# A change to a kernel

A Trainium2 kernel in raw Bass. Each change is traced through the code before it is run; then its result is given, and at the end why.

## The inputs

From the reference program:

~~~python
kernel_name = 'mk_seq_postln_d2_jaxref_r8_f533c4'
~~~

The reference program's inputs, by name, type and shape:

~~~text
L0_attn_hidden_states: float32 [4, 1024, 128]
L0_attn_W_in: float32 [128, 772]
L0_attn_conv_w: float32 [512, 4]
L0_attn_conv_b: float32 [512]
L0_attn_dt_bias: float32 [4]
L0_attn_A_log: float32 [4]
L0_attn_D: float32 [4]
L0_attn_rms_w: float32 [256]
L0_attn_W_out: float32 [256, 128]
L0_attn_ln_g: float32 [128]
L0_attn_ln_b: float32 [128]
L0_ffn_norm1_w: float32 [128]
L0_ffn_norm2_w: float32 [128]
L0_ffn_Wq: float32 [128, 128]
L0_ffn_Wdkv: float32 [64, 128]
L0_ffn_Wuk: float32 [128, 64]
L0_ffn_Wuv: float32 [128, 64]
L0_ffn_Wo: float32 [128, 128]
L0_ffn_ln_g: float32 [64]
L0_ffn_ln_b: float32 [64]
L0_ffn_gate_w: float32 [4, 128]
L0_ffn_gate_b: float32 [4]
L0_ffn_W1: float32 [4, 512, 128]
L0_ffn_b1: float32 [4, 512]
L0_ffn_W2: float32 [4, 128, 512]
L0_ffn_b2: float32 [4, 128]
L1_attn_Wq: float32 [128, 128]
L1_attn_bq: float32 [128]
L1_attn_Wk: float32 [128, 128]
L1_attn_bk: float32 [128]
L1_attn_Wv: float32 [128, 128]
L1_attn_bv: float32 [128]
L1_attn_Wo: float32 [128, 128]
L1_attn_bo: float32 [128]
L1_ffn_W_fc: float32 [512, 128]
L1_ffn_ln_w: float32 [512]
L1_ffn_ln_b: float32 [512]
L1_ffn_W_proj: float32 [128, 512]
~~~

## The kernel

This version passes the check below. Parts that the changes do not touch are left out, as marked.

~~~python
from contextlib import ExitStack
import numpy as np
import concourse.bass as bass
from concourse import mybir
F32 = mybir.dt.float32
BF16 = mybir.dt.bfloat16
I32 = mybir.dt.int32
ACT = mybir.ActivationFunctionType
ALU = mybir.AluOpType
AX = mybir.AxisListType
P = 128
BATCH, SEQ, DM = 4, 1024, 128
TOK = BATCH * SEQ
TILES = TOK // P
TPB = SEQ // P
G = 4
W = G * P
DIN, NST, NH, HD, TAPS = 256, 128, 4, 64, 4
NBLK = (DIN + 2 * NST) // P
ZB = DIN // P
EPS_RMS, EPS_LN = 1e-5, 1e-5
AH, AD, LAT, NE, HID = 16, 8, 64, 4, 512
EPS_RMS2 = 1e-6
SPLITS = 3
SROWS = SPLITS * SPLITS * AD
SHIFT_ROW = 96
MASKED = -1e30
# ... lines 28 to 34 stand in the diff
        self.eng, self.sem, self.start, self.before, self.per = eng, sem, start, start + step * per, per
        self.count = 0
    def __call__(self, instruction):
        self.count += 1
        instruction.then_inc(self.sem, 1)
        self.eng.wait_ge(self.sem, self.before + self.count)
    def end(self):
        assert self.count == self.per, (self.count, self.per)
class Signals:
    def __init__(self, nc, ctx):
        self.nc, self.ctx = nc, ctx
        self.loaded, self.chain = self.new("loaded"), self.new("chain")
        self.loads = self.links = 0
        self.set_up = self.new("set_up")
    def new(self, name):
        return self.ctx.enter_context(self.nc.semaphore(name))
def start_free(eng, *sems):
    for s in sems:
        eng.sem_inc(s, FREE)
def inverse_root(eng, link, v, y, t, h):
    eng.tensor_scalar(h, v, -0.5, None, ALU.mult)
    link(eng.tensor_scalar(y.bitcast(I32), v.bitcast(I32), -0.5, MAGIC, ALU.mult, ALU.add))
    for _ in range(3):
        link(eng.tensor_tensor(t, y, y, ALU.mult))
        link(eng.tensor_tensor(t, t, h, ALU.mult))
        link(eng.scalar_tensor_tensor(out=y, in0=t, scalar=1.5, in1=y, op0=ALU.add, op1=ALU.mult))
ROOT_LINKS = 10
class NormScratch:
    def __init__(self, sb, name, n=G):
        self.st = sb(name + "_stats", [P, n, 6], F32)
        self.sum = sb(name + "_sum", [P, n], F32)
        self.dif = sb(name + "_dif", [P, n], F32)
        self.m2 = sb(name + "_m2", [P, n], F32)
        self.v = sb(name + "_var", [P, n], F32)
        self.y = sb(name + "_rstd", [P, n], F32)
        self.t = sb(name + "_t", [P, n], F32)
        self.h = sb(name + "_h", [P, n], F32)
        self.b = sb(name + "_shift", [P, n], F32)
NORM_LINKS = 4 + ROOT_LINKS + 2
def layer_norm(eng, link, s, src, dst, eps, width, n=G, done=None):
    for k in range(n):
        last = eng.bn_stats(s.st[:, k, :], src(k))
    link(last)
    norm_scales(eng, link, s, eps, width)
    for k in range(n):
        last = eng.tensor_scalar(dst(k), src(k), s.y[:, k:k + 1], s.b[:, k:k + 1], ALU.mult, ALU.add)
    if done is None:
        link(last)
    else:
        last.then_inc(done, 1)
def norm_scales(eng, link, s, eps, width):
    eng.tensor_tensor(s.sum[:, :], s.st[:, :, 1], s.st[:, :, 4], ALU.add)
    eng.tensor_tensor(s.dif[:, :], s.st[:, :, 1], s.st[:, :, 4], ALU.subtract)
    link(eng.scalar_tensor_tensor(out=s.m2[:, :], in0=s.st[:, :, 2], scalar=eps * width, in1=s.st[:, :, 5],
                                  op0=ALU.add, op1=ALU.add))
    link(eng.scalar_tensor_tensor(out=s.dif[:, :], in0=s.dif[:, :], scalar=0.25, in1=s.dif[:, :],
                                  op0=ALU.mult, op1=ALU.mult))
    link(eng.scalar_tensor_tensor(out=s.v[:, :], in0=s.m2[:, :], scalar=1.0 / width, in1=s.dif[:, :],
                                  op0=ALU.mult, op1=ALU.add))
    inverse_root(eng, link, s.v[:, :], s.y[:, :], s.t[:, :], s.h[:, :])
    link(eng.scalar_tensor_tensor(out=s.b[:, :], in0=s.sum[:, :], scalar=-0.5, in1=s.y[:, :],
                                  op0=ALU.mult, op1=ALU.mult))
def mamba(nc, signals, x_all, tri, past, ones, ident, d, stop):
    with ExitStack() as ctx:
        def sb(name, shape, dt=F32):
            return ctx.enter_context(nc.sbuf_tensor(name, shape, dt))
        def sem(name):
            return signals.new(name)
        ps = ctx.enter_context(nc.psum_tensor("mamba_psum", [P, 8, 512], F32))
# ... lines 104 to 112 left out
        xT = sb("xT", [P, TOK])
        xTb = xT[:, :].rearrange("p (b l) -> p b l", b=BATCH)
        w_in = sb("w_in", [P, 2 * DIN + 2 * NST + NH])
        conv_w = sb("conv_w", [P, NBLK, TAPS])
        conv_b = sb("conv_b", [P, NBLK])
        dcol = sb("dcol", [P, ZB])
        rms_w = sb("rms_w", [P, ZB])
        w_out = sb("w_out", [P, ZB, DM])
        dt_bias = sb("dt_bias", [P, NH])
        a_log = sb("a_log", [P, NH])
        ln_g = sb("ln_g", [P, DM])
        ln_b = sb("ln_b", [P, DM])
# ... lines 125 to 146 left out
        square = sb("square", [P, TILES])
        r = sb("r", [P, TILES])
        rv = sb("rv", [P, TILES])
        rt = sb("rt", [P, TILES])
        rh = sb("rh", [P, TILES])
# ... lines 152 to 157 stand in the diff
        dt_ready = sem("dt_ready")
        carry_sum = sem("carry_sum")
# ... lines 160 to 186 left out
        scales_ready = sem("scales_ready")
        act_chain = sem("mamba_act_chain")
# ... lines 189 to 214 stand in the diff
                def project(i, n):
                    col = DIN + n * P if n < NBLK else (n - NBLK) * P
# ... lines 217 to 289 left out
                with pe.Fori(0, TPB // 2 - 1) as m:
                    for p in range(2):
                        step(2 * m + p, p)
                step(TPB - 2, 0)
# ... lines 294 to 299 stand in the diff
                nc.scalar.activation(au[:, :, :], au[:, :, :], ACT.Exp, scale=-1.0).then_inc(act_chain, 1)
                act.wait_ge(act_chain, 1)
                nc.scalar.activation(au[:, :, :], au[:, :, :], ACT.Ln, bias=ones[:, 0:1]).then_inc(dt_act, 1)
# ... lines 303 to 319 left out
                def keep_tail():
                    nc.scalar.copy(pre[:, :, :, 0:TAPS - 1], pre[:, :, :, P:P + TAPS - 1]).then_inc(tail_kept, 1)
# ... lines 322 to 326 left out
                def step(i, p, more=True):
# ... lines 328 to 330 left out
                    nc.scalar.copy(btok[:, :, :].rearrange("p b n -> p (b n)"), btokp).then_inc(btok_ready, 1)
# ... lines 332 to 367 left out
                for k in range(TILES // 2, TILES):
                    nc.scalar.activation(x_all[:, k, :], h[:, k, :], ACT.Identity, bias=ns.b[:, k:k + 1],
                                         scale=ns.y[:, k:k + 1])
            @block.gpsimd
# ... lines 372 to 377 stand in the diff
                pool.wait_ge(carry_ready, 1)
                with pool.Fori(0, TPB) as i:
# ... lines 380 to 398 left out
            def _(dve):
                dve.wait_ge(loaded, ALL)
# ... lines 401 to 416 left out
                def convolve(i, link):
                    dve.wait_ge(tail_kept, i + 1)
                    dve.wait_ge(xbc_ready, FREE + 4 * i)
                    for pair in (0, 2):
                        for tap in range(TAPS):
                            for n in (pair, pair + 1):
                                o = cv[:, n, :].rearrange("p (b l) -> p b l", b=BATCH)
                                src = pre[:, n, :, tap:tap + P]
# ... lines 425 to 436 left out
                def step(i, p, link, more=True):
# ... lines 438 to 477 left out
                    nc.vector.tensor_tensor(state[:, :, :], state[:, :, :], newp, ALU.add).then_inc(state_ready, 1)
# ... lines 479 to 482 left out
                with dve.Fori(0, TPB // 2 - 1) as m:
                    looped = Chain(dve, chain, link.count, m, 2 * MAMBA_LINKS)
                    for p in range(2):
                        step(2 * m + p, p, looped)
                    looped.end()
                link = Chain(dve, chain, link.count + (TPB // 2 - 1) * 2 * MAMBA_LINKS)
# ... lines 489 to 494 stand in the diff
                for k in every:
                    last = nc.vector.scalar_tensor_tensor(out=h[:, k, :], in0=h[:, k, :], scalar=r[:, k:k + 1],
                                                          in1=x_all[:, k, :], op0=ALU.mult, op1=ALU.add)
# ... lines 498 to 523 left out
def latent_attention(nc, signals, x_all, ident, d, v_all, o_all, q_dram, k_dram):
    with ExitStack() as ctx:
        def sb(name, shape, dt=F32):
            return ctx.enter_context(nc.sbuf_tensor(name, shape, dt))
        def sem(name):
            return signals.new(name)
        ps = ctx.enter_context(nc.psum_tensor("attn_psum", [P, 8, 512], F32))
# ... lines 531 to 538 stand in the diff
        sin = sb("sin", [P, SEQ])
# ... lines 540 to 560 stand in the diff
        neg = sb("neg", [P, 2, 4, TPB])
        nm = sb("nm", [P, 4 * TPB])
# ... lines 563 to 568 stand in the diff
        folded = sem("attn_folded")
        padded = sem("stacks_padded")
        v_padded = sem("v_padded")
# ... lines 572 to 585 stand in the diff
        rest_ready = sem("rest_ready")
        mid_ready = sem("mid_ready")
        low_ready = sem("low_ready")
        parts_out = [sem(f"parts_out{k}") for k in range(2)]
        stack_loaded = [sem(f"stack_loaded{k}") for k in range(SLOTS)]
# ... lines 591 to 600 left out
        exp_done = sem("exp_done")
        pv_done = sem("pv_done")
        acc_read = sem("acc_read")
        oT_done = sem("oT_done")
        rec_ready = sem("rec_ready")
        o_read = sem("o_read")
        HALVES = SEQ // W
        STEPS = BATCH * HALVES
        NG = BATCH * SLOTS
        units = []
        for t in range(TPB):
            for part in range(2):
                width = min(512, (t + 1) * P - part * 512)
# ... lines 614 to 616 left out
        exps = [(hf, j, max(0, j * P - hf * 512)) for hf in range(HALVES) for j in range(4 * hf + 4)]
        NX = len(exps)
        assert NU % 2 == 0 and NX % 2 == 0
        signals.loads += 16 * 12
        with nc.Block() as block:
# ... lines 622 to 646 stand in the diff
                            for j in range(SPLITS):
                                row = (i * SPLITS + j) * AD
                                part = i if dram is q_dram else j
                                sp.dma_start(
                                    st[row:row + AD, k, :, :],
                                    dram[bass.ds(n, 1), part, :, :].rearrange("n (c d) l -> (n d) c l", c=4))\
                                    .then_inc(stack_loaded[k], 16)
                def place_shift(n, k):
                    sp.wait_ge(shift_ready, n + 1)
# ... lines 656 to 665 stand in the diff
                        place_shift(b * SLOTS + g + 1, (g + 1) % SLOTS)
                        sp.wait_ge(pv_done, FREE + (b * SLOTS + g + 1) * NX)
                        load_stacks((b + 1) * SLOTS + g, g)
                for g in range(1, SLOTS):
                    place_shift(NG - SLOTS + g, g)
# ... lines 671 to 708 stand in the diff
                    pe.wait_ge(stack_loaded[g], STACK_DMAS * (b + 1))
                    for u, (t, part, c0, heads, width) in enumerate(units):
                        pe.wait_ge(max_read, n * NU + max(u - 1, 0))
                        diag = part * 512 + width == (t + 1) * P
# ... lines 713 to 723 left out
                    if not first:
                        pe.wait_ge(o_read, FREE + 2 * n - 1)
                    nc.tensor.transpose(ps[0:32, 7, 0:P], nm[:, :], ident[:, :]).then_inc(nmT_done, 1)
                    yield
                def exponentials(b, g, final=False):
                    n = b * SLOTS + g
                    def products(u):
                        hf, j, q0 = exps[u]
                        pe.wait_ge(exp_done, FREE + 2 * NX * n + 2 * u + 2)
                        if j == 0:
                            pe.wait_ge(acc_read, FREE + 2 * n + hf)
# ... lines 735 to 737 left out
                        last.then_inc(pv_done, 1)
                    def rows_back(hf):
                        pe.wait_ge(acc_read, FREE + 2 * n + hf + 1)
                        pe.wait_ge(o_read, FREE + 2 * n + hf)
# ... lines 742 to 748 left out
                    for u, (hf, j, q0) in enumerate(exps):
                        diag = j * P >= hf * 512
                        for pair in range(2):
                            v = 2 * u + pair
                            pe.wait_ge(exp_done, FREE + 2 * NX * n + max(v - 1, 0))
# ... lines 754 to 782 left out
                for g in range(SLOTS - 1):
                    both(exponentials(BATCH - 1, g), maxima(BATCH - 1, g + 1))
                for _ in exponentials(BATCH - 1, SLOTS - 1, final=True):
                    pass
# ... lines 787 to 810 stand in the diff
                    nc.scalar.copy(oc[:, :], ps[:, 4, :]).then_inc(acc_read, 1)
                with act.Fori(0, NG) as n:
                    for u, (hf, j, q0) in enumerate(exps):
                        for pair in range(2):
                            act.wait_ge(st_done, 2 * NX * n + 2 * u + pair + 1)
                            if pair == 0:
                                act.wait_ge(pv_done, FREE + NX * n + max(u - 1, 0))
                            nc.scalar.activation(pt[:, u % 2, 2 * pair:2 * pair + 2, q0:512],
                                                 ps[:, 2 * pair:2 * pair + 2, q0:512], ACT.Exp,
                                                 scale=float(AD) ** -0.5).then_inc(exp_done, 1)
                        if u == 4:
                            keep(n, 0)
# ... lines 823 to 848 stand in the diff
                with pool.Fori(1, NG // 2) as m:
                    for k in range(2):
                        pool.wait_ge(pv_done, FREE + (2 * m + k - 1) * NX)
                        stage(2 * m + k, k)
            @block.vector
            def _(dve):
                nc.vector.memset(neg[:, :, :, :], -MASKED)
# ... lines 856 to 897 stand in the diff
                        nc.vector.tensor_reduce(
                            neg[:, part, c0:c0 + heads, t],
                            ps[:, 5 + u % 2, 0:heads * width].rearrange("p (c w) -> p c w", c=heads), AX.X, ALU.max,
# ... lines 901 to 910 left out
                    nc.vector.tensor_tensor(nmr[:, :], ps[0:32, 7, 0:P], shift[:, 0, :], ALU.subtract).then_inc(shift_rest, 1)
                    dve.wait_ge(shift_rest, n + 1)
                    nc.vector.tensor_copy(shift[:, 1, :], nmr[:, :]).then_inc(shift_ready, 1)
                def norm(n, hf):
                    dve.wait_ge(oT_done, FREE + 2 * n + hf + 1)
                    back = ps[:, 7, :].rearrange("p (t c m) -> p t c m", t=4, c=4)
                    nc.vector.reciprocal(rec[:, :, :], back[:, :, :, AD]).then_inc(rec_ready, 1)
                    dve.wait_ge(rec_ready, 2 * n + hf + 1)
                    nc.vector.tensor_tensor(
                        o_all[:, bass.ds(n, 1), 4 * hf:4 * hf + 4, :].rearrange("p n t (c d) -> p (n t) c d", c=4),
                        back[:, :, :, 0:AD], rec[:, :, :].unsqueeze(3).to_broadcast([P, 4, 4, AD]), ALU.mult)\
                        .then_inc(o_read, 1)
# ... lines 923 to 931 left out
SLOTS = AH // 4
SHIFTS = 2
# ... lines 934 to 940 stand in the diff
            return ctx.enter_context(nc.sbuf_tensor(name, shape, dt))
        def sem(name):
            return signals.new(name)
        ps = ctx.enter_context(nc.psum_tensor("moe_psum", [P, 8, 512], F32))
# ... lines 945 to 957 left out
        xn = sb("moe_xn", [P, G, DM])
        xnT = sb("moe_xnT", [P, 2, W])
        ss = sb("moe_ss", [P, G])
        rv = sb("moe_rv", [P, G])
        r = sb("moe_r", [P, G])
        rt = sb("moe_rt", [P, G])
        rh = sb("moe_rh", [P, G])
# ... lines 965 to 969 left out
        ns = NormScratch(sb, "moenorm")
        loaded, chain = signals.loaded, signals.chain
        folded = sem("moe_folded")
        ost_ready = sem("ost_ready")
        oT_done = sem("moe_oT_done")
# ... lines 975 to 977 left out
        xn_ready = sem("moe_xn_ready")
        xnT_done = sem("moe_xnT_done")
        xnT_ready = sem("moe_xnT_ready")
# ... lines 981 to 992 left out
        HALVES = SEQ // W
        STEPS = BATCH * HALVES
        HB = HID // P
        small = ps[:, 0, :]
        signals.loads += 16 * 9
        with nc.Block() as block:
# ... lines 999 to 1007 left out
            def _(pe):
                pe.wait_ge(loaded, signals.loads)
                pe.wait_ge(folded, 1)
                def front(s, hf):
# ... lines 1012 to 1093 left out
            def _(act):
                act.wait_ge(loaded, signals.loads)
                def front(s, hf, first=False):
# ... lines 1097 to 1117 left out
                def step(s, hf, more=True):
                    ahead = front(s + 1, 1 - hf) if more else iter(())
                    for k, _ in enumerate(relus(s)):
                        if k in ACT_FRONT:
                            next(ahead, None)
                    for _ in ahead:
                        pass
# ... lines 1125 to 1130 left out
            def _(dve):
# ... lines 1132 to 1134 left out
                def front(b, s, hf, step):
                    x_now = x_all[:, bass.ds(b * TPB + hf * G, G), :]
# ... lines 1137 to 1175 left out
                def back(b, s, hf, step):
# ... lines 1177 to 1200 left out
                    x_now = x_all[:, bass.ds(b * TPB + hf * G, G), :]
# ... lines 1202 to 1224 left out
def flow_attention(nc, signals, x_all, ones, ident, d):
    with ExitStack() as ctx:
        def sb(name, shape, dt=F32):
            return ctx.enter_context(nc.sbuf_tensor("fl_" + name, shape, dt))
        def sem(name):
            return signals.new("fl_" + name)
        ps = ctx.enter_context(nc.psum_tensor("flow_psum", [P, 8, 512], F32))
        PAIR = 2
# ... lines 1233 to 1239 left out
        wq, wk, wv, wo = (sb(n, [P, DM]) for n in ("wq", "wk", "wv", "wo"))
# ... lines 1241 to 1246 left out
        xs = sb("xs", [P, PAIR, TPB, DM])
        xT = sb("xT", [P, PAIR, SEQ])
# ... lines 1249 to 1263 left out
        weight = sb("weight", [P, PAIR, TPB, AH])
# ... lines 1265 to 1267 left out
        ns = [NormScratch(sb, f"norm{s}", TPB) for s in seqs]
        loaded, chain = signals.loaded, signals.chain
# ... lines 1270 to 1274 left out
        done = {n: sem(n) for n in names}
# ... lines 1276 to 1474 left out
def ternary_mlp(nc, signals, x_all, ones, ident, d, out):
    with ExitStack() as ctx:
        def sb(name, shape, dt=F32):
            return ctx.enter_context(nc.sbuf_tensor("tm_" + name, shape, dt))
        def sem(name):
            return signals.new("tm_" + name)
        ps = ctx.enter_context(nc.psum_tensor("mlp_psum", [P, 8, 512], F32))
        HB = FH // P
        STEPS = TILES // G
# ... lines 1484 to 1492 left out
        ln_b = sb("ln_b", [P, HB])
        xs = sb("xs", [P, 2, G, DM])
        xT = sb("xT", [P, 2, W])
# ... lines 1496 to 1498 left out
        ns = NormScratch(sb, "norm_h")
        ns2 = NormScratch(sb, "norm_x")
        loaded, chain = signals.loaded, signals.chain
# ... lines 1502 to 1535 left out
                def front(s, hf):
                    pe.wait_ge(xs_ready, s + 1)
                    for t in range(G):
                        last = nc.tensor.transpose(ps[:, 0, t * P:(t + 1) * P], xs[:, hf, t, :], ident[:, :])
                    last.then_inc(xT_done, 1)
                    pe.wait_ge(xT_ready, s + 1)
                    for t in range(G):
                        pe.wait_ge(g_ready, 4 * s + max(t - 1, 0))
                        nc.tensor.matmul(ps[:, 1 + t % 2, :], xT[:, hf, t * P:(t + 1) * P], wf3[:, :],
                                         start=True, stop=True).then_inc(h_done, 1)
# ... lines 1546 to 1571 left out
                def front(s, hf):
                    act.wait_ge(xT_done, s + 1)
                    nc.scalar.copy(xT[:, hf, :], ps[:, 0, :]).then_inc(xT_ready, 1)
                    if not isinstance(s, int) or s >= 2:
                        act.wait_ge(nT_done, FREE + 4 * (s - 1))
                    for t in range(G):
                        act.wait_ge(h_done, 4 * s + t + 1)
                        nc.scalar.activation(g[:, hf, t, :], ps[:, 1 + t % 2, :], ACT.Gelu).then_inc(g_ready, 1)
                def back(s, hf):
                    act.wait_ge(y_done, FREE + s)
                    for k in range(HB):
                        act.wait_ge(nT_done, FREE + 4 * s + k + 1)
                        nc.scalar.activation(nT[:, k, :], ps[:, 3 + k, :], ACT.Identity, bias=ln_b[:, k:k + 1],
                                             scale=ln_w[:, k:k + 1]).then_inc(nT_ready, 1)
# ... lines 1586 to 1616 left out
                def front(s, hf, step):
                    dve.wait_ge(g_ready, 4 * s + 4)
                    layer_norm(nc.vector, step, ns, lambda t: g[:, hf, t, :], lambda t: g[:, hf, t, :], EPS_LN, FH, done=n_ready)
                def back(m, hf, step):
                    s = 2 * m + hf
                    dve.wait_ge(y_done, FREE + s + 1)
                    dve.wait_ge(stored[hf], 16 * m)
                    nc.vector.tensor_tensor(y[:, hf, :, :], ps[:, 7, :].rearrange("p (t n) -> p t n", t=G), x_now(s), ALU.add)\
                        .then_inc(y_read, 1)
                    dve.wait_ge(y_read, FREE + s + 1)
                    layer_norm(nc.vector, step, ns2, lambda t: y[:, hf, t, :], lambda t: y[:, hf, t, :], EPS_LN, DM, done=y_ready)
# ... lines 1628 to 1648 left out
def build(nc, d, out, stop=4):
    with ExitStack() as ctx:
        def sb(name, shape, dt=F32):
            return ctx.enter_context(nc.sbuf_tensor(name, shape, dt))
        x_all = sb("x_all", [P, TILES, DM])
        tri = sb("tri", [P, P])
        past = sb("past", [P, P])
        ones = sb("ones", [P, P])
        ident = sb("ident", [P, P])
        signals = Signals(nc, ctx)
# ... lines 1659 to 1668 left out
                o_all = layer.enter_context(nc.sbuf_tensor("o_all", [P, BATCH * SLOTS, TPB, 32], F32))
# ... lines 1670 to 1698 left out
    row, col = np.arange(P)[:, None], np.arange(P)[None, :]
# ... lines 1700 to 1704 left out
    wq = np.asarray(inp["L0_ffn_Wq"]).T
    f["wq"] = np.ascontiguousarray(np.stack([wq, wq[:, swap]], 1))
    f["wdkv"] = np.ascontiguousarray(np.asarray(inp["L0_ffn_Wdkv"]).T)
    wuk = np.asarray(inp["L0_ffn_Wuk"]).T
# ... lines 1709 to 1716 left out
    f["cos"] = np.tile(np.cos(angle).T, (2 * AH, 1)).astype(np.float32)
    f["sin"] = np.tile(np.tile(np.sin(angle).T, (2, 1)) * sign, (AH, 1)).astype(np.float32)
# ... lines 1719 to 1759 left out
~~~

## The check

Each version is built for the chip and then run in the instruction-level simulator with its race detector on. The run must end, and the outputs must be finite and agree with the reference within bounds. A version can fail by a data race, a semaphore race, a deadlock, NaN or inf, wrong values, a read of memory that it has not written, or a refusal by the build. The simulator fills memory that was never written with NaN and refuses most reads of bytes that still belong to an earlier tile. The race detector takes semaphore waits and drains, with what follows from them, as order. Queue order serves between TensorE's matmuls and transposes, except in the row-tile case below; on another engine it does not order a compute instruction's write after an earlier compute instruction's read, whatever the distance. It also counts as data races, when nothing orders them, two engines on one PSUM bank and 32-partition quadrant, reads included; two matmuls from different row tiles of one tiling mode into one bank and quadrant; and two Pool instructions in which different Q7 cores both read or both write the same 16 partitions, the cores being counted from each operand's start partition. A wait on an engine's compute instruction covers its earlier compute instructions. Most reads of SBUF or PSUM bytes last written under another tensor's name are refused, padding included.

## Change 1, to the kernel above

~~~diff
--- before.py
+++ after.py
@@ -28,7 +28,7 @@
 FLOW_EPS = 1e-6
 FH = 512
 GAMMA_EPS = 1e-6
-FREE = 1
+FREE = 2
 MAGIC = 1597463007.0
 class Chain:
     def __init__(self, eng, sem, start=0, step=0, per=0):
@@ -152,6 +152,7 @@
         nmean = sb("nmean", [P, TILES])
         ns = NormScratch(sb, "mnorm", TILES)
         loaded, chain = signals.loaded, signals.chain
+        first_loaded, x_loaded = sem("first_loaded"), sem("x_loaded")
         dt_raw = sem("dt_raw")
         e_abs = sem("e_abs")
         dt_act = sem("dt_act")
@@ -189,26 +190,21 @@
         with nc.Block() as block:
             @block.sync
             def _(sp):
-                for dst, src in ((xT[:, :], d["xT"]), (w_in[:, :], d["w_in"]), (x_all[:, :, :], d["x"]),
-                                 (tri[:, :], d["tri"]), (past[:, :], d["past"]), (ident[:, :], d["ident"]),
-                                 (conv_w[:, :, :], d["conv_w"]), (conv_b[:, :], d["conv_b"]),
-                                 (dcol[:, :], d["dcol"]), (rms_w[:, :], d["rms_w"]),
-                                 (w_out[:, :, :], d["w_out"])):
-                    sp.dma_start(dst, src).then_inc(loaded, 16)
-                for dst, src in ((dt_bias, d["dt_bias"]), (a_log, d["a_log"]), (ln_g, d["m_ln_g"]),
-                                 (ln_b, d["m_ln_b"])):
-                    sp.dma_start(dst[:, :], src.partition_broadcast(P)).then_inc(loaded, 16)
+                sp.dma_start(w_in[:, :], d["w_in"]).then_inc(first_loaded, 16)
+                sp.dma_start(xT[:, :], d["xT"]).then_inc(first_loaded, 16)
+                sp.dma_start(x_all[:, :, :], d["x"]).then_inc(x_loaded, 16)
                 start_free(sp, dec_done, dec_exp, mix_ready, new_done, out_done, out_read, ss_done, xbc_ready,
                            xdd_ready, y_done, yg_ready)
-            ALL = signals.loads = 16 * 15
+            ALL = signals.loads = 16 * 12
             @block.tensor
             def _(pe):
-                pe.wait_ge(loaded, ALL)
+                pe.wait_ge(first_loaded, 32)
                 for t in range(TILES):
                     last = nc.tensor.matmul(ps[:, 4, NH * t:NH * t + NH], xT[:, t * P:(t + 1) * P],
                                             w_in[:, 2 * DIN + 2 * NST:], start=True, stop=True)
                 last.then_inc(dt_raw, 1)
                 pe.wait_ge(dt_ready, 1)
+                pe.wait_ge(loaded, ALL)
                 flat = ada[:, :, :].rearrange("p t h -> p (t h)")
                 nc.tensor.matmul(ps[:, 5, 0:P], past[:, :], flat, start=True, stop=True)
                 nc.tensor.matmul(ps[:, 5, P:2 * P], ones[:, :], flat, start=True, stop=True).then_inc(carry_sum, 1)
@@ -294,6 +290,14 @@
                 step(TPB - 1, 1, more=False)
             @block.scalar
             def _(act):
+                for dst, src in ((dt_bias, d["dt_bias"]), (a_log, d["a_log"]), (ln_g, d["m_ln_g"]),
+                                 (ln_b, d["m_ln_b"])):
+                    act.dma_start(dst[:, :], src.partition_broadcast(P)).then_inc(loaded, 16)
+                for dst, src in ((tri[:, :], d["tri"]), (past[:, :], d["past"]), (ident[:, :], d["ident"]),
+                                 (conv_w[:, :, :], d["conv_w"]), (conv_b[:, :], d["conv_b"]),
+                                 (dcol[:, :], d["dcol"]), (rms_w[:, :], d["rms_w"]),
+                                 (w_out[:, :, :], d["w_out"])):
+                    act.dma_start(dst, src).then_inc(loaded, 16)
                 act.wait_ge(loaded, ALL)
                 nc.scalar.activation(a_log[:, :], a_log[:, :], ACT.Exp).then_inc(dt_act, 1)
                 act.wait_ge(e_abs, 1)
@@ -372,6 +376,7 @@
             def _(pool):
                 nc.gpsimd.memset(pre[:, :, :, 0:TAPS - 1], 0.0).then_inc(tail_kept, 1)
                 pool.wait_ge(loaded, ALL)
+                pool.wait_ge(x_loaded, 16)
                 nc.gpsimd.tensor_tensor(xb[:, :, :], x_all[:, :, :], ln_b[:, :].unsqueeze(1).to_broadcast([P, TILES, DM]),
                                         ALU.add).then_inc(xb_ready, 1)
                 pool.wait_ge(dt_ready, 1)
@@ -489,6 +494,7 @@
                 step(TPB - 2, 0, link)
                 step(TPB - 1, 1, link, more=False)
                 every = range(TILES)
+                dve.wait_ge(x_loaded, 16)
                 dve.wait_ge(out_read, FREE + TPB)
                 link(nc.vector.tensor_scalar(rv[:, :], square[:, :], 1.0 / DIN, EPS_RMS, ALU.mult, ALU.add))
                 inverse_root(nc.vector, link, rv[:, :], r[:, :], rt[:, :], rh[:, :])
@@ -531,8 +537,8 @@
         norm1_w = sb("norm1_w", [P, 1])
         wq = sb("wq", [P, 2, DM])
         wdkv = sb("wdkv", [P, LAT])
-        wuk = sb("wuk", [LAT, 2, DM])
-        wuv = sb("wuv", [LAT, DM])
+        wuk = sb("wuk", [P, 2, DM])
+        wuv = sb("wuv", [P, DM])
         lat_g = sb("lat_g", [LAT, 1])
         lat_b = sb("lat_b", [LAT, 1])
         cos = sb("cos", [P, SEQ])
@@ -540,21 +546,18 @@
         identb = sb("identb", [P, P], BF16)
         mask_q = sb("mask_q", [P, P], BF16)
         mask_k = sb("mask_k", [P, P], BF16)
-        ss = sb("attn_ss", [P, G])
-        rv = sb("attn_rv", [P, G])
-        r = sb("attn_r", [P, G])
-        rt = sb("attn_rt", [P, G])
-        rh = sb("attn_rh", [P, G])
-        xs = sb("attn_xs", [P, G, DM])
-        xn = sb("attn_xn", [P, G, DM])
-        xnT = sb("attn_xnT", [P, W])
-        lat = sb("lat", [P, G, LAT])
-        latT = sb("latT", [LAT, W])
-        ns = NormScratch(sb, "latnorm")
-        rot = sb("rot", [P, 2, W])
-        rot2 = sb("rot2", [P, 2, W])
-        rest = sb("rest", [P, 2, W])
-        parts = sb("parts", [P, 2, SPLITS, SEQ], BF16)
+        ss = sb("attn_ss", [P, TILES])
+        rv = sb("attn_rv", [P, TILES])
+        r = sb("attn_r", [P, TILES])
+        rt = sb("attn_rt", [P, TILES])
+        rh = sb("attn_rh", [P, TILES])
+        xn = sb("attn_xn", [P, 2, G, DM])
+        xnT = sb("attn_xnT", [P, 2, W])
+        lat_all = sb("lat_all", [P, TILES, LAT])
+        lat = sb("lat", [P, 2, G, LAT])
+        latT = sb("latT", [P, 2, W])
+        ns = NormScratch(sb, "latnorm", TILES)
+        parts = sb("parts", [P, 2, SPLITS, W], BF16)
         qst = sb("qst", [STACK, SLOTS, 4, SEQ], BF16)
         kst = sb("kst", [STACK, SLOTS, 4, SEQ], BF16)
         vst = sb("vst", [P, 2, TPB, 4, 32])
@@ -563,6 +566,9 @@
         nmr = sb("nmr", [32, P])
         shift = sb("shift", [32, 2, P], BF16)
         pt = sb("pt", [P, 2, 4, 512])
+        rot = pt[:, :, 0, :]
+        rot2 = pt[:, :, 1, :]
+        rest = pt[:, :, 2, :]
         oc = sb("oc", [P, 512])
         rec = sb("rec", [P, 4, 4])
         loaded, chain = signals.loaded, signals.chain
@@ -572,14 +578,9 @@
         xn_ready = sem("xn_ready")
         xnT_done = sem("xnT_done")
         xnT_ready = sem("xnT_ready")
+        small_done = sem("small_done")
+        small_read = sem("small_read")
         q_done = sem("q_done")
-        lat_done = sem("lat_done")
-        lat_ready = sem("lat_ready")
-        latT_done = sem("latT_done")
-        latT_ready = sem("latT_ready")
-        k_done = sem("k_done")
-        v_done = sem("v_done")
-        v_read = sem("v_read")
         rope_ready = sem("rope_ready")
         rot_ready = sem("rot_ready")
         hi_ready = sem("hi_ready")
@@ -622,25 +623,16 @@
             @block.sync
             def _(sp):
                 for dst, src in ((norm1_w[:, :], d["norm1_w"]), (wq[:, :, :], d["wq"]), (wdkv[:, :], d["wdkv"]),
-                                 (wuk[:, :, :], d["wuk"]), (wuv[:, :], d["wuv"]), (lat_g[:, :], d["lat_g"]),
+                                 (wuk[0:LAT, :, :], d["wuk"]), (wuv[0:LAT, :], d["wuv"]), (lat_g[:, :], d["lat_g"]),
                                  (lat_b[:, :], d["lat_b"]), (cos[:, :], d["cos"]), (sin[:, :], d["sin"]),
                                  (identb[:, :], d["identb"]), (mask_q[:, :], d["mask_q"]),
                                  (mask_k[:, :], d["mask_k"])):
                     sp.dma_start(dst, src).then_inc(loaded, 16)
-                start_free(sp, acc_read, exp_done, latT_done, lat_ready, low_ready, oT_done, o_read, pv_done,
-                           rope_ready, v_read, xnT_done, *parts_out)
+                start_free(sp, acc_read, exp_done, oT_done, o_read, pv_done, q_done, low_ready, rope_ready, small_read,
+                           xnT_done, *parts_out)
                 for k in range(SLOTS):
                     sp.dma_start(qst[SROWS:SHIFT_ROW, k, :, :], d["pad"][0:SHIFT_ROW - SROWS, :, :]).then_inc(padded, 16)
                     sp.dma_start(kst[SROWS:STACK, k, :, :], d["pad"]).then_inc(padded, 16)
-                with sp.Fori(0, BATCH) as b:
-                    for hf in range(HALVES):
-                        sp.wait_ge(low_ready, FREE + 4 * b + 2 * hf + 2)
-                        sl = slice(hf * W, (hf + 1) * W)
-                        for g in range(SLOTS):
-                            for s, dram in ((0, q_dram), (1, k_dram)):
-                                sp.dma_start(
-                                    dram[bass.ds(b * SLOTS + g, 1), :, :, sl].rearrange("n s r l -> r (n s) l"),
-                                    parts[32 * g:32 * g + 32, s, :, sl]).then_inc(parts_out[hf], 16)
                 def load_stacks(n, k):
                     for dram, st in ((q_dram, qst), (k_dram, kst)):
                         for i in range(SPLITS):
@@ -656,10 +648,24 @@
                     for s in range(SHIFTS):
                         sp.dma_start(qst[SHIFT_ROW + s:SHIFT_ROW + s + 1, k, :, :], shift[:, s, :])\
                             .then_inc(shift_placed, 16)
+                def store_parts(w, b):
+                    for hf in range(HALVES):
+                        sp.wait_ge(low_ready, FREE + STEPS * w + 2 * b + hf + 1)
+                        for g in range(SLOTS):
+                            sp.dma_start(
+                                (q_dram, k_dram)[w][bass.ds(b * SLOTS + g, 1), :, :, hf * W:(hf + 1) * W]
+                                .rearrange("n s r l -> r (n s) l"), parts[32 * g:32 * g + 32, hf, :, :])\
+                                .then_inc(parts_out[hf], 16)
+                with sp.Fori(0, BATCH) as b:
+                    store_parts(0, b)
+                for k in range(SLOTS):
+                    store_parts(1, k)
+                    if k == 0:
+                        for hf in range(HALVES):
+                            sp.wait_ge(parts_out[hf], FREE + PARTS_DMAS * (BATCH + 1))
+                    load_stacks(k, k)
                 for hf in range(HALVES):
-                    sp.wait_ge(parts_out[hf], FREE + 16 * 2 * SLOTS * BATCH)
-                for k in range(SLOTS):
-                    load_stacks(k, k)
+                    sp.wait_ge(parts_out[hf], FREE + PARTS_DMAS * 2 * BATCH)
                 place_shift(0, 0)
                 with sp.Fori(0, BATCH - 1) as b:
                     for g in range(SLOTS):
@@ -671,38 +677,31 @@
             @block.tensor
             def _(pe):
                 pe.wait_ge(loaded, signals.loads)
-                pe.wait_ge(folded, 1)
-                with pe.Fori(0, BATCH) as b:
-                    for hf in range(HALVES):
-                        s = HALVES * b + hf
-                        pe.wait_ge(xn_ready, s + 1)
-                        for t in range(G):
-                            last = nc.tensor.transpose(ps[:, 0, t * P:(t + 1) * P], xn[:, t, :], ident[:, :])
-                        last.then_inc(xnT_done, 1)
-                        pe.wait_ge(xnT_ready, s + 1)
-                        pe.wait_ge(lat_ready, FREE + s)
-                        for t in range(G):
-                            last = nc.tensor.matmul(ps[:, 3, t * LAT:(t + 1) * LAT], xnT[:, t * P:(t + 1) * P],
-                                                    wdkv[:, :], start=True, stop=True)
-                        last.then_inc(lat_done, 1)
-                        pe.wait_ge(rope_ready, FREE + 2 * s)
-                        nc.tensor.matmul(ps[:, 1, :], wq[:, 0, :], xnT[:, :], start=True, stop=True)
-                        pe.wait_ge(lat_ready, FREE + s + 1)
-                        nc.tensor.matmul(ps[:, 2, :], wq[:, 1, :], xnT[:, :], start=True, stop=True).then_inc(q_done, 1)
-                        for t in range(G):
-                            last = nc.tensor.transpose(ps[0:LAT, 4, t * P:(t + 1) * P], lat[:, t, :], ident[:, :])
-                        last.then_inc(latT_done, 1)
-                        pe.wait_ge(latT_ready, s + 1)
-                        for k in range(2):
-                            last = nc.tensor.matmul(ps[:, 5 + k, :], wuk[:, k, :], latT[:, :], start=True, stop=True)
-                        last.then_inc(k_done, 1)
-                        pe.wait_ge(v_read, FREE + s)
-                        for t in range(G):
-                            last = nc.tensor.matmul(ps[:, 7, t * P:(t + 1) * P], latT[:, t * P:(t + 1) * P], wuv[:, :],
-                                                    start=True, stop=True)
-                        last.then_inc(v_done, 1)
-                pe.wait_ge(rope_ready, FREE + 2 * STEPS)
-                pe.wait_ge(v_read, FREE + STEPS)
+                pe.wait_ge(folded, 2)
+                for w in range(2):
+                    rows = (P, LAT)[w]
+                    with pe.Fori(0, BATCH) as b:
+                        for hf in range(HALVES):
+                            s = STEPS * w + HALVES * b + hf
+                            src, dst = ((xn, xnT), (lat, latT))[w]
+                            pe.wait_ge(xn_ready, s + 1)
+                            for t in range(G):
+                                last = nc.tensor.transpose(ps[0:rows, hf, t * P:(t + 1) * P], src[:, hf, t, :], ident[:, :])
+                            last.then_inc(xnT_done, 1)
+                            pe.wait_ge(xnT_ready, s + 1)
+                            pe.wait_ge(small_read, FREE + s - 1)
+                            for t in range(G):
+                                width, wt = ((LAT, wdkv), (DM, wuv))[w]
+                                last = nc.tensor.matmul(ps[:, 2 + hf, t * width:(t + 1) * width],
+                                                        dst[:, hf, t * P:(t + 1) * P], wt[:, :], start=True, stop=True)
+                            last.then_inc(small_done, 1)
+                            pe.wait_ge(rope_ready, FREE + s - 1)
+                            for k in range(2):
+                                last = nc.tensor.matmul(ps[:, 4 + 2 * hf + k, :], (wq, wuk)[w][:, k, :], dst[:, hf, :],
+                                                        start=True, stop=True)
+                            last.then_inc(q_done, 1)
+                pe.wait_ge(low_ready, FREE + 2 * STEPS)
+                pe.wait_ge(small_read, FREE + 2 * STEPS)
                 pe.wait_ge(padded, 16 * 2 * SLOTS)
                 def maxima(b, g, first=False):
                     n = b * SLOTS + g
@@ -787,24 +786,40 @@
             @block.scalar
             def _(act):
                 act.wait_ge(loaded, signals.loads)
-                with act.Fori(0, BATCH) as b:
-                    for hf in range(HALVES):
-                        s = HALVES * b + hf
-                        act.wait_ge(xnT_done, FREE + s + 1)
-                        nc.scalar.copy(xnT[:, :], ps[:, 0, :]).then_inc(xnT_ready, 1)
-                        act.wait_ge(latT_done, FREE + s + 1)
-                        nc.scalar.activation(latT[:, :], ps[0:LAT, 4, :], ACT.Identity, bias=lat_b[:, 0:1],
-                                             scale=lat_g[:, 0:1]).then_inc(latT_ready, 1)
-                        act.wait_ge(v_done, s + 1)
+                def front(w, b, hf):
+                    s = STEPS * w + HALVES * b + hf
+                    act.wait_ge(xnT_done, FREE + s + 1)
+                    act.wait_ge(q_done, FREE + s - 1)
+                    if w == 0:
+                        nc.scalar.copy(xnT[:, hf, :], ps[:, hf, :]).then_inc(xnT_ready, 1)
+                    else:
+                        nc.scalar.activation(latT[0:LAT, hf, :], ps[0:LAT, hf, :], ACT.Identity, bias=lat_b[:, 0:1],
+                                             scale=lat_g[:, 0:1]).then_inc(xnT_ready, 1)
+                    act.wait_ge(small_done, s + 1)
+                    if w == 0:
+                        nc.scalar.copy(lat_all[:, bass.ds(b * TPB + hf * G, G), :],
+                                       ps[:, 2 + hf, 0:G * LAT].rearrange("p (t n) -> p t n", t=G)).then_inc(small_read, 1)
+                    else:
                         vdst = v_all[:, bass.ds(4 * b, 4), 4 * hf:4 * hf + 4, :]
-                        nc.scalar.copy(vdst, ps[:, 7, :].rearrange("p (t g m) -> p g t m", t=4, g=4)).then_inc(v_read, 1)
-                        for w in range(2):
-                            dst = parts[:, w, :, hf * W:(hf + 1) * W]
-                            act.wait_ge(rot_ready, 2 * s + w + 1)
-                            act.wait_ge(parts_out[hf], FREE + 16 * 2 * SLOTS * b)
-                            nc.scalar.copy(dst[:, 0, :], rot[:, w, :]).then_inc(hi_ready, 1)
-                            act.wait_ge(rest_ready, 2 * s + w + 1)
-                            nc.scalar.copy(dst[:, 1, :], rest[:, w, :]).then_inc(mid_ready, 1)
+                        nc.scalar.copy(vdst, ps[:, 2 + hf, :].rearrange("p (t g m) -> p g t m", t=4, g=4))\
+                            .then_inc(small_read, 1)
+                def back(w, b, hf):
+                    s = STEPS * w + HALVES * b + hf
+                    act.wait_ge(rot_ready, s + 1)
+                    act.wait_ge(parts_out[hf], FREE + PARTS_DMAS * (BATCH * w + b))
+                    nc.scalar.copy(parts[:, hf, 0, :], rot[:, hf, :]).then_inc(hi_ready, 1)
+                    act.wait_ge(rest_ready, s + 1)
+                    nc.scalar.copy(parts[:, hf, 1, :], rest[:, hf, :]).then_inc(mid_ready, 1)
+                for w in range(2):
+                    front(w, 0, 0)
+                    with act.Fori(0, BATCH - 1) as b:
+                        front(w, b, 1)
+                        back(w, b, 0)
+                        front(w, b + 1, 0)
+                        back(w, b, 1)
+                    front(w, BATCH - 1, 1)
+                    back(w, BATCH - 1, 0)
+                    back(w, BATCH - 1, 1)
                 def keep(n, hf):
                     act.wait_ge(pv_done, FREE + NX * n + (4 if hf == 0 else NX))
                     act.wait_ge(oT_done, FREE + 2 * n + hf)
@@ -823,26 +838,21 @@
                     keep(n, 1)
             @block.gpsimd
             def _(pool):
-                with pool.Fori(0, BATCH) as b:
-                    for hf in range(HALVES):
-                        s = HALVES * b + hf
-                        for w in range(2):
-                            pool.wait_ge(rope_ready, FREE + 2 * s + w + 1)
-                            pool.wait_ge(low_ready, FREE + 2 * s)
-                            nc.gpsimd.tensor_tensor(rot[:, w, :], rot[:, w, :], rot2[:, w, :], ALU.add)\
-                                .then_inc(rot_ready, 1)
-                            dst = parts[:, w, :, hf * W:(hf + 1) * W]
-                            pool.wait_ge(hi_ready, 2 * s + w + 1)
-                            nc.gpsimd.tensor_tensor(rest[:, w, :], rot[:, w, :], dst[:, 0, :], ALU.subtract)\
+                for w in range(2):
+                    with pool.Fori(0, BATCH) as b:
+                        for hf in range(HALVES):
+                            s = STEPS * w + HALVES * b + hf
+                            pool.wait_ge(hi_ready, s + 1)
+                            nc.gpsimd.tensor_tensor(rest[:, hf, :], rot[:, hf, :], parts[:, hf, 0, :], ALU.subtract)\
                                 .then_inc(rest_ready, 1)
-                            pool.wait_ge(mid_ready, 2 * s + w + 1)
-                            nc.gpsimd.tensor_tensor(dst[:, 2, :], rest[:, w, :], dst[:, 1, :], ALU.subtract)\
+                            pool.wait_ge(mid_ready, s + 1)
+                            nc.gpsimd.tensor_tensor(parts[:, hf, 2, :], rest[:, hf, :], parts[:, hf, 1, :], ALU.subtract)\
                                 .then_inc(low_ready, 1)
                 def stage(n, k):
                     nc.gpsimd.tensor_copy(vst[:, k, :, :, 0:AD],
                                           v_all[:, bass.ds(n, 1), :, :].rearrange("p n t (c d) -> p (n t) c d", c=4))\
                         .then_inc(v_staged, 1)
-                pool.wait_ge(v_read, FREE + STEPS)
+                pool.wait_ge(small_read, FREE + 2 * STEPS)
                 pool.wait_ge(v_padded, 2)
                 stage(0, 0)
                 stage(1, 1)
@@ -856,42 +866,60 @@
                 nc.vector.memset(vst[:, :, :, :, :], 0.0).then_inc(v_padded, 1)
                 dve.wait_ge(v_padded, 1)
                 nc.vector.memset(vst[:, :, :, :, AD], 1.0).then_inc(v_padded, 1)
+                nc.vector.memset(wuk[LAT:P, :, :], 0.0)
+                nc.vector.memset(wuv[LAT:P, :], 0.0)
+                nc.vector.memset(latT[LAT:P, :, :], 0.0).then_inc(folded, 1)
+                link = Chain(dve, chain, signals.links)
+                squares = o_all[:, :, :, :].rearrange("p n t m -> p (n t m)").rearrange("p (k n) -> p k n", k=TILES)
+                for k in range(TILES):
+                    last = nc.vector.tensor_tensor_reduce(squares[:, k, :], x_all[:, k, :], x_all[:, k, :], 1.0,
+                                                          0.0, ALU.mult, ALU.add, ss[:, k:k + 1])
+                link(last)
+                link(nc.vector.tensor_scalar(rv[:, :], ss[:, :], 1.0 / DM, EPS_RMS2, ALU.mult, ALU.add))
+                inverse_root(nc.vector, link, rv[:, :], r[:, :], rt[:, :], rh[:, :])
                 dve.wait_ge(loaded, signals.loads)
-                for w in (wq[:, 0, :], wq[:, 1, :], wdkv[:, :]):
-                    last = nc.vector.tensor_scalar(w, w, norm1_w[:, 0:1], None, ALU.mult)
+                for weight in (wq[:, 0, :], wq[:, 1, :], wdkv[:, :]):
+                    last = nc.vector.tensor_scalar(weight, weight, norm1_w[:, 0:1], None, ALU.mult)
                 last.then_inc(folded, 1)
-                with dve.Fori(0, BATCH) as b:
-                    step = Chain(dve, chain, signals.links, b, ATTN_LINKS)
-                    for hf in range(HALVES):
-                        s = HALVES * b + hf
-                        x_now = x_all[:, bass.ds(b * TPB + hf * G, G), :]
-                        dve.wait_ge(xnT_done, FREE + s)
-                        step(nc.vector.tensor_copy(xs[:, :, :], x_now))
-                        for t in range(G):
-                            last = nc.vector.tensor_tensor_reduce(xn[:, t, :], xs[:, t, :], xs[:, t, :], 1.0, 0.0,
-                                                                  ALU.mult, ALU.add, ss[:, t:t + 1])
-                        step(last)
-                        step(nc.vector.tensor_scalar(rv[:, :], ss[:, :], 1.0 / DM, EPS_RMS2, ALU.mult, ALU.add))
-                        inverse_root(nc.vector, step, rv[:, :], r[:, :], rt[:, :], rh[:, :])
-                        for t in range(G):
-                            last = nc.vector.tensor_scalar(xn[:, t, :], xs[:, t, :], r[:, t:t + 1], None, ALU.mult)
-                        last.then_inc(xn_ready, 1)
-                        dve.wait_ge(lat_done, s + 1)
-                        dve.wait_ge(latT_done, FREE + s)
-                        layer_norm(nc.vector, step, ns, lambda t: ps[:, 3, t * LAT:(t + 1) * LAT],
-                                   lambda t: lat[:, t, :], EPS_LN, LAT, done=lat_ready)
-                        dve.wait_ge(q_done, s + 1)
-                        dve.wait_ge(low_ready, FREE + 2 * s)
-                        for w in range(2):
-                            if w == 1:
-                                dve.wait_ge(k_done, s + 1)
-                            pq = ps[:, 1 + 4 * w, :]
-                            ps_ = ps[:, 2 + 4 * w, :]
-                            sl = slice(hf * W, (hf + 1) * W)
-                            nc.vector.tensor_tensor(rot[:, w, :], pq, cos[:, sl], ALU.mult)
-                            nc.vector.tensor_tensor(rot2[:, w, :], ps_, sin[:, sl], ALU.mult).then_inc(rope_ready, 1)
-                    step.end()
-                signals.links += BATCH * ATTN_LINKS
+                def front(w, b, hf):
+                    s = STEPS * w + HALVES * b + hf
+                    dve.wait_ge(xnT_done, FREE + s - 1)
+                    for t in range(G):
+                        k = bass.ds(b * TPB + (hf * G + t), 1)
+                        if w == 0:
+                            last = nc.vector.tensor_scalar(xn[:, hf, t, :], x_all[:, k, :].rearrange("p k n -> p (k n)"),
+                                                           r[:, k], None, ALU.mult)
+                        else:
+                            last = nc.vector.tensor_scalar(lat[:, hf, t, :], lat_all[:, k, :].rearrange("p k n -> p (k n)"),
+                                                           ns.y[:, k], ns.b[:, k], ALU.mult, ALU.add)
+                    last.then_inc(xn_ready, 1)
+                def back(w, b, hf):
+                    s = STEPS * w + HALVES * b + hf
+                    sl = slice(hf * W, (hf + 1) * W)
+                    dve.wait_ge(q_done, FREE + s + 1)
+                    dve.wait_ge(low_ready, FREE + s - 1)
+                    nc.vector.tensor_tensor(rot[:, hf, :], ps[:, 4 + 2 * hf, :], cos[:, sl], ALU.mult)
+                    nc.vector.tensor_tensor(rot2[:, hf, :], ps[:, 5 + 2 * hf, :], sin[:, sl], ALU.mult)\
+                        .then_inc(rope_ready, 1)
+                    dve.wait_ge(rope_ready, FREE + s + 1)
+                    nc.vector.tensor_tensor(rot[:, hf, :], rot[:, hf, :], rot2[:, hf, :], ALU.add).then_inc(rot_ready, 1)
+                for w in range(2):
+                    if w == 1:
+                        dve.wait_ge(small_read, FREE + STEPS)
+                        for k in range(TILES):
+                            last = nc.vector.bn_stats(ns.st[:, k, :], lat_all[:, k, :])
+                        link(last)
+                        norm_scales(nc.vector, link, ns, EPS_LN, LAT)
+                    front(w, 0, 0)
+                    with dve.Fori(0, BATCH - 1) as b:
+                        front(w, b, 1)
+                        back(w, b, 0)
+                        front(w, b + 1, 0)
+                        back(w, b, 1)
+                    front(w, BATCH - 1, 1)
+                    back(w, BATCH - 1, 0)
+                    back(w, BATCH - 1, 1)
+                signals.links = link.start + link.count
                 def maxima(n):
                     for u, (t, part, c0, heads, width) in enumerate(units):
                         dve.wait_ge(max_done, n * NU + u + 1)
@@ -934,7 +962,7 @@
 STACK = SHIFT_ROW + SHIFTS
 STACK_DMAS = 16 * 2 * SPLITS * SPLITS
 BACK_AT, NORM_AT = 6, 29
-ATTN_LINKS = 2 * (1 + 1 + 1 + ROOT_LINKS + NORM_LINKS - 1)
+PARTS_DMAS = 16 * SLOTS
 def experts(nc, signals, x_all, ident, d, o_all):
     with ExitStack() as ctx:
         def sb(name, shape, dt=F32):
~~~

### Trace

1. The diff, hunk by hunk.
- `FREE` 1 to 2: start value of every `start_free` semaphore.
- Mamba sync and tensor: `xT` and `w_in` load on `first_loaded`, `x_all` on `x_loaded`; `ALL` falls to 16 * 12; PE waits on `first_loaded` 32, later on `loaded`.
- Mamba scalar: twelve loads move to the ACT queue.
- Pool and DVE: added waits on `x_loaded`.
- Attention buffers: `wuk`, `wuv`, `latT` get 128 partitions; `xn`, `xnT`, `lat`, `parts` become two halves; `lat_all` is new; `rot`, `rot2`, `rest` become views of `pt`.
- Semaphores: `small_done`, `small_read` are new; the `lat*`, `k_done`, `v_done`, `v_read` names go.
- Sync: `store_parts(w, b)` replaces the store loop; stack loads are interleaved.
- PE, ACT, Pool, DVE: two passes, w = 0 for queries and w = 1 for keys, s = 8w + 2b + hf.
- `PARTS_DMAS = 16 * SLOTS` replaces `ATTN_LINKS`.

2. Mamba loads. The ACT loop issues 4 + 8 = 12 transfers of 16, so `loaded` reaches 192, equal to `ALL`. PE's first matmuls read `xT` and `w_in` behind `pe.wait_ge(first_loaded, 32)`, the full count of both transfers. Pool reads `x_all` and `ln_b` behind both waits. DVE's tail has `dve.wait_ge(x_loaded, 16)` before its `in1=x_all`. The stretch of DVE code that is left out cannot be checked, but the printed reads are covered. Increments on the ACT queue come from its own DMAs, and no printed wait precedes them.

3. Does FREE = 2 let a wait pass early? With sp's increment the start is 2. For `small_read` the PE waits `FREE + s - 1`: 1 at s = 0, 2 at s = 1, 3 at s = 2. The first two pass on the initial value and the third needs ACT's read at s = 0, which used the same bank 2. Two halves, two credits; consistent.

4. Could another engine's increment meet such a wait before sp's? PE's first `xnT_done` increment follows `xn_ready`, which follows DVE's `wait_ge(xnT_done, 1)`, met only by sp. sp increments `q_done`, `low_ready`, `rope_ready`, `small_read` ahead of `xnT_done` in its list. The downstream increments therefore come after sp's. Closed by the list order on one sequencer together with those waits.

5. PSUM banks in the projection. Bank hf holds the transposes; PE writes it again at s + 2 after passing `xnT_ready` s + 1, raised by ACT's read. Banks 2 + hf are guarded by `small_read`. Banks 4 + 2hf and 5 + 2hf are guarded by `rope_ready`, whose increment rides on DVE's later `rot2` multiply. At s = 2 the wait is FREE + 1 = 3, so DVE has read s = 0. No two engines meet in a bank.

6. SBUF halves. `xnT[hf]` is rewritten at s after `q_done >= FREE + s - 1`, so the matmuls of s - 2 are over. `xn[hf]` is guarded by `xnT_done` likewise. `rot[hf]` is rewritten after `low_ready >= FREE + s - 1`, which means Pool's last operation for s - 2; ACT's reads precede that through `hi_ready` and `mid_ready`. Pool's write of `rest` follows `hi_ready`, which follows `rot_ready` from DVE after that same `low_ready` wait. Ordered.

7. Unwritten rows. `wuk[LAT:P]`, `wuv[LAT:P]`, `latT[LAT:P]` are memset by DVE with a `folded` increment on the last, and PE waits for `folded` 2. Rows 0 to 63 of `latT` come from ACT and those of the weights from DMA behind `loaded`. `lat_all` is read by DVE after `small_read >= FREE + 8`, that is, after all eight copies. `o_all` as scratch for squares is only written before its later use.

8. `parts` and `parts_out`. AH = 8, so SLOTS = 2 and PARTS_DMAS = 32. One `store_parts(w, b)` call does, for each hf, two DMAs of 16, adding 32 to each `parts_out[hf]`. ACT's `back` waits `FREE + PARTS_DMAS * (BATCH * w + b)`: 2 at (0,0), 34 at (0,1), 130 at (1,0), 226 at (1,3).

9. How many calls are made? `with sp.Fori(0, BATCH) as b: store_parts(0, b)` makes four, so `parts_out[hf]` reaches 2 + 128 = 130. Then `for k in range(SLOTS): store_parts(1, k)` makes k = 0 and k = 1 only: 162, then 194. With BATCH = 4, are key batches 2 and 3 stored elsewhere? After that loop come the waits on `FREE + PARTS_DMAS * 2 * BATCH` = 2 + 256 = 258, then `place_shift(0, 0)` and the stack loop, which only loads. The hunks and the printed lines between them join without a gap in this block, and no other engine's code increments `parts_out`.

10. The run. For k = 0, sp waits `low_ready >= 2 + 8 + 1 = 11`, then 12, stores, waits `parts_out` 162 and issues `load_stacks(0, 0)`. For k = 1 it waits 13 and 14, stores, and issues `load_stacks(1, 1)`; these transfers raise only `stack_loaded`. sp then stands at `parts_out[0] >= 258` while the final value is 194.

11. The other side. ACT's `back(1, 2, 0)` needs 2 + 32 * 6 = 194, which is met. `back(1, 3, 0)` needs 226, which nothing supplies, so ACT stops. `hi_ready` stays at 14, Pool waits for 15, and `low_ready` stops at 2 + 14 = 16. PE waits `low_ready >= FREE + 16` = 18, and DVE waits for PE's maxima. All five engines stand.

12. Could an earlier fault come first? The PE reads of 128-row `latT` and `wuk` are defined; DRAM reads of n = 0 and 1 come after the full count of every store of batch 0 on both halves. The DMA page of the Trainium skill requires the full count of 16 per DMA, and here each wait covers all outstanding stores.

13. Forecast: nothing printed points to a race before the stop. The missing key stores for batches 2 and 3 leave sp at 194 against 258 and ACT at 194 against 226 on every schedule. The expected outcome is a hang in the attention block.

Verdict before the run: it deadlocks (chance of passing: 3 in 100).

### Result

The version passed the check.

## Why change 1 passed

A near version failed with a data race:

~~~text
RaceCondition: Single-core race (core 0)
WRITE(attn_xn) without proper synchronization with prior op WRITE(attn_xn) which is DVE instruction #534, but this WRITE is only synchronized with DVE instructions through #529.
Prior Instruction I-5762 : DVE TENSOR_TENSOR_REDUCE out=[dt.float32@attn_xn_set:[[1024, 128], [1, 128]], dt.float32@attn_ss_set:[[32, 128], [1, 1]]] in=[dt.float32@x_all_set:[[4096, 128], [1, 128]], dt.float32@x_all_set:[[4096, 128], [1, 128]], 0, 1] isa_opcode=174 verify=True op_name=TENSOR_TENSOR_REDUCE rd1_en=True subdim=0 shape=CustomDveShape.TTSS imm2=0.0 row=1 perf_max=0 stateful=False 
[cut]
~~~

From that version to this one:

~~~diff
--- before.py
+++ after.py
@@ -871,6 +871,7 @@
                 nc.vector.memset(latT[LAT:P, :, :], 0.0).then_inc(folded, 1)
                 link = Chain(dve, chain, signals.links)
+                squares = o_all[:, :, :, :].rearrange("p n t m -> p (n t m)").rearrange("p (k n) -> p k n", k=TILES)
                 for k in range(TILES):
-                    last = nc.vector.tensor_tensor_reduce(xn[:, k % 2, k // 2 % G, :], x_all[:, k, :], x_all[:, k, :], 1.0,
+                    last = nc.vector.tensor_tensor_reduce(squares[:, k, :], x_all[:, k, :], x_all[:, k, :], 1.0,
                                                           0.0, ALU.mult, ALU.add, ss[:, k:k + 1])
                 link(last)
~~~

It holds because every wait on `parts_out` can be met and the 32 squares never share bytes.

The printed constants are `AH, AD, LAT, NE, HID = 16, 8, 64, 4, 512`, so `SLOTS = AH // 4` is 4 and `PARTS_DMAS` is 64. Each `store_parts` call issues four DMAs of 16 per half. Four query calls raise `parts_out[hf]` from 2 to 258. `for k in range(SLOTS)` makes four key calls, to 514, which is `FREE + PARTS_DMAS * 2 * BATCH`.

The place that most easily broke is the sum of squares. The near version wrote `xn[:, k % 2, k // 2 % G, :]`: eight slices for 32 values of `k`, so `k` and `k + 8` wrote one slice with no wait between. The message names exactly this: a WRITE of `attn_xn` against an earlier `TENSOR_TENSOR_REDUCE` write, DVE #534, with order only through #529.

Here `squares[:, k, :]` gives each `k` its own 128 columns; `o_all` has 16 * 8 * 32 = 4096 per partition, which is 32 * 128. `link(last)` then waits on the last reduce before the sums are used, and that covers the later writes of `o_all` by `norm` too. The deciding rule, that queue order on DVE does not order two writes, comes from the check's rules and the message.

On a chip. No chip run of this version is shown, and a pass in the simulator leaves that open.

The trace in hindsight. Step 8 is where it went wrong: "AH = 8, so SLOTS = 2 and PARTS_DMAS = 32." The second value of the tuple, `AD`, was taken for `AH`; the line `AH, AD, LAT, NE, HID = 16, 8, 64, 4, 512` shows 16. The per-partition slice `parts[32 * g:32 * g + 32, hf, :, :]` also needs four groups to cover 128 rows. Steps 9, 10, 11 and 13 inherit the error: the counts 130, 162, 194 and the demands 226 and 258 are all false. ACT's `back(1, 3, 0)` waits for 450, reached after seven calls, and `parts_out` ends at 514. Step 12 inherits the error too in counting only the stack loads n = 0 and 1: there are four, n = 0 to 3, all of batch 0, so its point about order stands.

Step 7 passed over `squares` in one clause, "is only written before its later use". It did not check that 32 slices fit `o_all` without overlap, nor name `link(last)`, which orders all 32 reduces before the read of `ss` and the later writes of `o_all`. The credit, PSUM and half-buffer counts in steps 3 to 6 stand.

To carry over. When a loop over one constant stands in for another, as `range(SLOTS)` does for batches here, read each constant from its own position in the assignment before counting. When a reduce discards its elementwise output, check that unwaited writes each get their own bytes.
